# A change to a kernel

A Trainium2 kernel in raw Bass. Each change is traced through the code before it is run; then its result is given, and at the end why.

## The inputs

From the reference program:

~~~python
kernel_name = 'mk_vit_tower_d1_tok_img768_r4_f8819a'
~~~

The reference program's inputs, by name, type and shape:

~~~text
x: float32 [64, 3, 224, 224]
L0_tok_W: float32 [192, 768]
L0_tok_b: float32 [192]
L0_attn_W_attn: float32 [576, 192]
L0_attn_W_out: float32 [192, 192]
L0_attn_lambda_q1: float32 [8]
L0_attn_lambda_k1: float32 [8]
L0_attn_lambda_q2: float32 [8]
L0_attn_lambda_k2: float32 [8]
L0_ffn_gate_w: float32 [192, 4]
L0_ffn_gate_b: float32 [4]
L0_ffn_gate_center: float32 [4]
L0_ffn_w1: float32 [4, 192, 768]
L0_ffn_b1: float32 [4, 768]
L0_ffn_w2: float32 [4, 768, 192]
L0_ffn_b2: float32 [4, 192]
~~~

## The kernel

This version passes the check below. Parts that the changes do not touch are left out, as marked.

~~~python
import math
from contextlib import ExitStack
import concourse.bass as bass
from concourse import mybir
from concourse.alu_op_type import AluOpType as ALU
F32 = mybir.dt.float32
BF16 = mybir.dt.bfloat16
I32 = mybir.dt.int32
ACT = mybir.ActivationFunctionType
AX = mybir.AxisListType
IMAGES, CHANNELS, PIXELS, PATCH = 64, 3, 224, 16
SIDE = PIXELS // PATCH
TOK = SIDE * SIDE
N = IMAGES * TOK
IN = CHANNELS * PATCH * PATCH
D = 192
HEADS, SUBS, HD = 12, 2, 8
DV = SUBS * HD
E, HID = 4, 768
EPS = 1e-5
LAMBDA_INIT = 0.8 - 0.6 * math.exp(-0.3 * 12)
SCALE = 1.0 / math.sqrt(HD)
KD = 96
ND = D // KD
KI = IN // 128
DG = D + E
GT = 7
GTOK = GT * 128
GROUPS = N // GTOK
STEPS = 2 * GT
QKV_HALF = 3 * D // 2
PE_HEADS = 9
TILE = 512
SLOTS = TILE // 128
REGION = N + TILE
TILES = (N - E) // TILE + E
LEAST_TILES = -(-N // TILE)
SPARE = TILES - LEAST_TILES
SPARE_ROW = E * REGION
ALL_ROWS = SPARE_ROW + SPARE * TILE
ROW = D + E + 1
NO_TOKEN = 1 << 24
KH = HID // 128
def wait(engine, sem, value, passed=None):
    if isinstance(value, int):
        if value > 0:
            engine.wait_ge(sem, value)
        return
    engine.wait_ge(sem, value)
    if passed is not None:
        engine.sem_inc(passed, 1)
def prepare(nc, sem, c, a, passed):
    with ExitStack() as ctx:
        def sb(name, shape, dt=F32):
            return ctx.enter_context(nc.sbuf_tensor(name, shape, dt))
# ... lines 56 to 69 left out
        p_mean = ctx.enter_context(nc.psum_tensor("p_mean", [KD, 512], F32))
        p_fold = ctx.enter_context(nc.psum_tensor("p_fold", [128, 512], F32))
# ... lines 72 to 75 left out
        LOADS = 16 * 14
        with nc.Block() as block:
            @block.sync
            def _(sp):
                sp.dma_start(w_nat[:], a["tok_W"].rearrange("(k p) i -> p k i", k=ND)).then_inc(loaded, 16)
                sp.dma_start(wo_nat[:], a["W_out"].rearrange("(k p) i -> p k i", k=ND)).then_inc(loaded, 16)
                sp.dma_start(gate[:], a["gate_w"].rearrange("(k p) e -> p k e", k=ND)).then_inc(loaded, 16)
                sp.dma_start(bcol[:], a["tok_b_col"]).then_inc(loaded, 16)
                sp.dma_start(c["WT"][:, :, 0:D], a["tok_WT"].rearrange("(k p) h -> p k h", k=KI)).then_inc(loaded, 16)
                sp.dma_start(c["bias"][:, 0:D], a["tok_b"].partition_broadcast(128)).then_inc(loaded, 16)
                sp.dma_start(c["WqkvT"][:], a["W_attnT"].rearrange("(k p) f -> p k f", k=ND)).then_inc(loaded, 16)
                sp.dma_start(c["WoT"][:, :, 0:D], a["W_outT"].rearrange("(k p) f -> p k f", k=ND)).then_inc(loaded, 16)
                for i, name in enumerate(("lambda_q1", "lambda_k1", "lambda_q2", "lambda_k2")):
                    sp.dma_start(lam[:, i, :], a[name].partition_broadcast(128)).then_inc(loaded, 16)
                sp.dma_start(gbias[:, 0, :], a["gate_b"].partition_broadcast(128)).then_inc(loaded, 16)
                sp.dma_start(gbias[:, 1, :], a["gate_center"].partition_broadcast(128)).then_inc(loaded, 16)
            @block.gpsimd
            def _(pool):
                nc.gpsimd.memset(c["ident"][:], 0.0).then_inc(ids, 1)
                nc.gpsimd.memset(ones[:], 1.0).then_inc(ids, 1)
                nc.gpsimd.memset(c["ones_b"][:], 1.0).then_inc(ids, 1)
                pool.wait_ge(ids, 3)
                nc.gpsimd.affine_select(out=c["ident"][:], in_=c["ident"][:], compare_op=ALU.not_equal, fill=1.0,
                                        base=0, pattern=[[-1, 128]], channel_multiplier=1).then_inc(ids, 1)
                nc.gpsimd.affine_select(out=c["before"][:], in_=ones[:], compare_op=ALU.is_gt, fill=0.0,
                                        base=0, pattern=[[1, 128]], channel_multiplier=-1).then_inc(ids, 1)
                nc.gpsimd.iota(c["number"][:], pattern=[[128, GT]], base=0, channel_multiplier=1,
                               allow_small_or_imprecise_dtypes=True).then_inc(ids, 1)
                pool.wait_ge(ids, 6)
                for e in range(E):
                    nc.gpsimd.memset(c["next_row"][:, e:e + 1], float(e * REGION)).then_inc(made, 1)
# ... lines 107 to 135 left out
            def _(act):
                act.wait_ge(lam_step, 3)
                nc.scalar.activation(edots[:], dots[:], ACT.Exp).then_inc(lam_exp, 1)
            @block.tensor
            def _(pe):
                pe.wait_ge(loaded, LOADS)
                pe.wait_ge(mean_set, 1)
                for k in range(ND):
                    mm = nc.tensor.matmul(p_mean[:, 0:E], mean_w[:], gate[:, k, :], start=k == 0, stop=k == ND - 1)
                mm.then_inc(means, 1)
                pe.wait_ge(gate_less, 1)
                pe.wait_ge(rep_set, 1)
                pe.wait_ge(scaled, 2)
                jobs = ([(w_nat, i * 128, 128) for i in range(KI)] + [(wo_nat, i * KD, KD) for i in range(ND)]
                        + [(brep, 0, 128)])
                for j, (w, at, m) in enumerate(jobs):
                    for k in range(ND):
                        mm = nc.tensor.matmul(p_fold[0:m, j * E:(j + 1) * E], w[:, k, at:at + m], gate0[:, k, :],
                                              start=k == 0, stop=k == ND - 1)
                mm.then_inc(folded, 1)
def attend(nc, sem, c, a, dram, passed):
    PATCH_AT, STATS_AT = 0, 0
    NORM_AT, QKV_AT = 1, 1
    SCORE_AT = 2
    PROB_AT = 3
    AV_AT = 4
    SUM_AT = 5
    OUT_AT = 6
    H1_AT = 7
    GATE_AT = 8
    SCATTER_AT = 15
    with ExitStack() as ctx:
        def sb(name, shape, dt=F32):
            return ctx.enter_context(nc.sbuf_tensor("at_" + name, shape, dt))
        def ps(name, shape):
            return ctx.enter_context(nc.psum_tensor("at_" + name, shape, F32))
        x_sb = [sb(f"x_sb{i}", [128, KI, GTOK]) for i in range(2)]
        h0_sb = [sb(f"h0_sb{i}", [128, DG]) for i in range(GT)]
        neg_mean = [sb(f"neg_mean{i}", [128, 1]) for i in range(2)]
        squares = [sb(f"squares{i}", [128, 1]) for i in range(2)]
# ... lines 176 to 179 left out
        neg_half = sb("neg_half", [128, 1])
        xn = [sb(f"xn{i}", [128, D]) for i in range(2)]
        xnT = sb("xnT", [KD, ND, 128])
# ... lines 183 to 195 left out
        rows = [sb(f"rows{i}", [128, GT, ROW]) for i in range(2)]
# ... lines 197 to 209 left out
        place_c = sb("place_c", [128, GT, E])
        slot = [sb(f"slot{i}", [128, GT], I32) for i in range(2)]
        number = sb("number_f", [128, GT])
        p_h = ps("p_h", [128, 512])
        p_t = ps("p_t", [KD, ND, 256])
        p_qkv = ps("p_qkv", [128, 2, 512])
        p_y = ps("p_y", [128, 512])
        p_yT = ps("p_yT", [KD, ND, 256])
        p_o = ps("p_o", [128, 512])
        p_rank = ps("p_rank", [128, 512])
        x_loaded = [sem(f"x_loaded{i}") for i in range(2)]
        scattered = [sem(f"scattered{i}") for i in range(STEPS)]
        (patch_done, h0_done, mean_done, squares_done, eps_done, rstd_done, shift_done, xn_done, t_done, t_copied, qkv_done, qkv_copied,
         qk_done, score_done, top_done, less_done, exp_done, den_done, inv_done, neg_done, prob_done, weight_done,
# ... lines 224 to 226 left out
                "qkv_done", "qkv_copied", "qk_done", "score_done", "top_done", "less_done", "exp_done", "den_done",
                "inv_done", "neg_done", "prob_done", "weight_done", "av_done", "sum_done", "y_copied", "y_rest",
                "yt_done", "yt_copied", "out_done", "h1_done", "mean_h_done", "squares_h_done"))
        (eps_h_done, rstd_h_done, gate_step, gate_done, top_e, tied_done, first_done, chosen_f, chosen_done, rank_done,
         place_done, base_done, placed, slot_done, number_set, number_next, constants) = (
            sem(n) for n in (
                "eps_h_done", "rstd_h_done", "gate_step", "gate_done", "top_e", "tied_done", "first_done", "chosen_f",
# ... lines 234 to 236 left out
            def __init__(self, i, u, lag):
                self.i, self.u = i + (u - lag) // STEPS, (u - lag) % STEPS
                self.tile = self.i * STEPS + self.u
                self.there = not isinstance(self.i, int) or (self.i >= 0 and self.tile < N // 128)
                self.two = self.u % 2
                self.slot = self.u % GT
                self.half = self.u // GT
                self.group = self.i * 2 + self.half
                self.last = self.slot == GT - 1
        def loop(engine, step):
            for i in range(2):
                for u in range(STEPS):
                    step(i, u)
            with engine.Fori(2, GROUPS // 2) as i:
                for u in range(STEPS):
                    step(i, u)
            for t in range(SCATTER_AT):
                step(GROUPS // 2 + t // STEPS, t % STEPS)
        with nc.Block() as block:
            @block.sync
            def _(sp):
                def load(half, row):
                    for k in range(KI):
                        sp.dma_start(x_sb[half][:, k, :], a["xT"][k, :, bass.ds(row, GTOK)]).then_inc(x_loaded[half], 16)
                load(0, 0)
                load(1, GTOK)
                with sp.Fori(0, GROUPS // 2 - 1) as i:
                    row = [sp.snap(i * STEPS * 128 + (2 + n) * GTOK) for n in range(2)]
                    read = [sp.snap(i * STEPS + (1 + n) * GT) for n in range(2)]
                    for n in range(2):
                        wait(sp, patch_done, read[n], passed)
                        load(n, row[n])
            @block.tensor
            def _(pe):
                def step(i, u):
                    t = At(i, u, PATCH_AT)
                    if t.there:
                        if t.slot == 0:
                            pe.wait_ge(x_loaded[t.half], t.i * (16 * KI) + 16 * KI)
                        wait(pe, h0_done, t.tile)
                        for k in range(KI):
# ... lines 278 to 394 left out
            def _(dve):
# ... lines 396 to 481 left out
                def put(t):
# ... lines 483 to 488 left out
                    nc.vector.tensor_tensor(c["next_row"][:], p_rank[:, GT * E:(GT + 1) * E], c["next_row"][:],
                                            ALU.add).then_inc(base_done, 1)
                    nc.vector.tensor_tensor(place_c[:], place[:], chosen[:], ALU.mult).then_inc(placed, 1)
                    dve.wait_ge(placed, g + 1)
                    with nc.allow_low_precision(reason="sums of whole numbers below 2^24"):
                        nc.vector.tensor_reduce(slot[t.half][:], place_c[:], AX.X, ALU.add).then_inc(slot_done, 1)
                dve.wait_ge(constants, 1 + E)
                loop(dve, step)
            @block.gpsimd
            def _(pool):
                def inverse_std(squares, eps_out, out, eps_sem, out_sem, count):
                    nc.gpsimd.tensor_scalar(eps_out, squares, 1.0 / D, EPS, ALU.mult, ALU.add).then_inc(eps_sem, 1)
                    wait(pool, eps_sem, count, passed)
                    nc.gpsimd.tensor_tensor(out, eps_out, neg_half[:].broadcast_to(list(eps_out.shape)),
                                            ALU.pow).then_inc(out_sem, 1)
                def step(i, u):
# ... lines 505 to 547 left out
                    if t.there:
# ... lines 549 to 555 left out
                        nc.gpsimd.indirect_dma_start(dram["rows"][0:ALL_ROWS, :],
                                                     bass.IndirectOffsetOnAxis(ap=slot[t.half][:, t.slot:t.slot + 1], axis=0),
                                                     rows[t.half][:, t.slot, :], None).then_inc(scattered[t.u], 16)
                nc.gpsimd.memset(neg_half[:], -0.5).then_inc(constants, 1)
                for e in range(E):
                    nc.gpsimd.memset(order[:, :, e:e + 1], float(E - e)).then_inc(constants, 1)
                nc.gpsimd.tensor_copy(number[:], c["number"][:]).then_inc(number_next, 1)
                pool.wait_ge(constants, 1 + E)
                loop(pool, step)
                for u in range(STEPS):
                    pool.wait_ge(scattered[u], 16 * (GROUPS // 2))
def experts(nc, sem, c, a, dram, out, passed):
    with ExitStack() as ctx:
        def sb(name, shape, dt=F32):
            return ctx.enter_context(nc.sbuf_tensor("experts_" + name, shape, dt))
        def ps(name, p=128):
            return ctx.enter_context(nc.psum_tensor("experts_" + name, [p, 512], F32))
        pad = sb("pad", [128, SLOTS, ROW])
        region = sb("region", [1, E])
        filled = sb("filled", [1, E])
        limit = sb("limit", [1, LEAST_TILES])
        over = sb("over", [1, E, LEAST_TILES])
        tiles_to = sb("tiles_to", [1, E])
        tiles_of = sb("tiles_of", [1, E])
        index = sb("index", [1, TILES])
        ended = sb("ended", [1, TILES, E])
        ended_t = sb("ended_t", [1, TILES, E])
        which = sb("which", [1, TILES])
        before = sb("before_t", [1, TILES])
        offset = sb("offset", [1, TILES])
        first_row = sb("first_row", [1, TILES])
        expert_i = sb("expert_i", [1, TILES], I32)
        row_i = sb("row_i", [1, TILES], I32)
        fill_i = sb("fill_i", [1, E], I32)
        x_in = [sb(f"x_in{u}", [128, SLOTS, ROW]) for u in range(2)]
        w1 = [sb(f"w1_{u}", [KD, ND, HID]) for u in range(2)]
        w2 = [sb(f"w2_{u}", [128, KH, D]) for u in range(2)]
        b1 = [sb(f"b1_{u}", [128, KH]) for u in range(2)]
        b2 = [sb(f"b2_{u}", [128, D]) for u in range(2)]
        h1b2 = [sb(f"h1b2_{u}", [128, SLOTS, D]) for u in range(2)]
        token = [sb(f"token{u}", [128, SLOTS], I32) for u in range(2)]
        stats = sb("stats_e", [128, SLOTS, 6])
# ... lines 598 to 600 left out
        neg_half = sb("neg_half_e", [128, 1])
        xn = [sb(f"xn_e{u}", [128, SLOTS, D]) for u in range(2)]
        xnT = [sb(f"xnT_e{u}", [KD, ND, TILE]) for u in range(2)]
        hT = sb("hT", [128, KH, TILE])
        y_out = [sb(f"y_out{u}", [128, SLOTS, D]) for u in range(2)]
        p_t = [ps(f"p_te{k}", KD) for k in range(ND)]
        p_h = [ps(f"p_he{i}") for i in range(4)]
        p_o = [ps(f"p_oe{i}") for i in range(2)]
        x_loaded = [sem(f"e_x_loaded{u}") for u in range(2)]
        w_loaded = [sem(f"e_w_loaded{u}") for u in range(2)]
        written = [sem(f"e_written{u}") for u in range(2)]
        names = ("pad_set", "iota_set", "table_step", "table_done", "padded", "stats_done", "mv_done", "eps_done",
                 "rstd_done", "xn_done", "t_done", "t_copied", "up_done", "gelu_done", "down_done", "y_done",
                 "h1b2_done", "token_done", "half_set")
        (pad_set, iota_set, table_step, table_done, padded, stats_done, mv_done, eps_done, rstd_done, xn_done, t_done,
         t_copied, up_done, gelu_done, down_done, y_done, h1b2_done, token_done, half_set) = (sem("e_" + n) for n in names)
        XL, WL = 16, 16 * 4
        def loop(engine, step):
            for j in range(2):
                step(j, j)
            with engine.Fori(1, TILES // 2 - 1) as i:
                for u in range(2):
                    step(i * 2 + u, u)
            for j in range(TILES - 2, TILES):
                step(j, j % 2)
        def later(j, n=1):
            return not isinstance(j, int) or j + n < TILES
        def round_of(j, u, per):
            return (j - u) * (per // 2) + per
        with nc.Block() as block:
            @block.sync
            def _(sp):
                def load(u, row, expert):
                    sp.dma_start(x_in[u][:], dram["rows"][bass.ds(row, TILE), :].rearrange("(p i) d -> p i d", p=128))\
                        .then_inc(x_loaded[u], 16)
                    for dst, src in ((w1[u][:], a["w1"][bass.ds(expert, 1)].rearrange("o (k p) f -> p (o k) f", k=ND)),
                                     (w2[u][:], a["w2"][bass.ds(expert, 1)].rearrange("o (k p) f -> p (o k) f", k=KH)),
                                     (b1[u][:], a["b1T"][bass.ds(expert, 1)].rearrange("o p k -> (o p) k")),
                                     (b2[u][:], a["b2"][bass.ds(expert, 1)].rearrange("o d -> (o d)").partition_broadcast(128))):
                        sp.dma_start(dst, src).then_inc(w_loaded[u], 16)
                def tile_of(j):
                    return (sp.value_load(row_i[0:1, bass.ds(j, 1)], min_val=0, max_val=ALL_ROWS - TILE),
                            sp.value_load(expert_i[0:1, bass.ds(j, 1)], min_val=0, max_val=E - 1))
                sp.wait_ge(table_done, 3)
                sp.wait_ge(pad_set, 1)
                for t in range(SPARE):
                    sp.dma_start(dram["rows"][SPARE_ROW + t * TILE:SPARE_ROW + (t + 1) * TILE, :]
                                 .rearrange("(p i) d -> p i d", p=128), pad[:]).then_inc(padded, 16)
                for e in range(E):
                    row = sp.value_load(fill_i[0:1, e:e + 1], min_val=0, max_val=ALL_ROWS - TILE)
                    sp.dma_start(dram["rows"][bass.ds(row, TILE), :].rearrange("(p i) d -> p i d", p=128),
                                 pad[:]).then_inc(padded, 16)
                sp.wait_ge(padded, 16 * (SPARE + E))
                for j in range(2):
                    load(j, *tile_of(j))
                with sp.Fori(0, TILES // 2 - 1) as i:
                    for u in range(2):
                        row, expert = tile_of(i * 2 + (2 + u))
                        downs = sp.snap(i * (2 * SLOTS) + (1 + u) * SLOTS)
                        tokens = sp.snap(i * 2 + (1 + u))
                        wait(sp, down_done, downs, passed)
                        wait(sp, token_done, tokens, passed)
                        load(u, row, expert)
            @block.gpsimd
            def _(pool):
                nc.gpsimd.memset(pad[:, :, 0:DG], 0.0)
                nc.gpsimd.memset(neg_half[:], -0.5)
                nc.gpsimd.memset(pad[:, :, DG:ROW], float(NO_TOKEN)).then_inc(pad_set, 1)
                nc.gpsimd.iota(limit[:], pattern=[[TILE, LEAST_TILES]], base=0, channel_multiplier=0,
                               allow_small_or_imprecise_dtypes=True).then_inc(iota_set, 1)
                nc.gpsimd.iota(index[:], pattern=[[1, TILES]], base=0, channel_multiplier=0,
                               allow_small_or_imprecise_dtypes=True).then_inc(iota_set, 1)
                nc.gpsimd.iota(region[:], pattern=[[REGION, E]], base=0, channel_multiplier=0,
                               allow_small_or_imprecise_dtypes=True).then_inc(iota_set, 1)
                pool.wait_ge(pad_set, 1)
                def normal(j, u):
                    wait(pool, mv_done, SLOTS * (j + 1), passed)
                    wait(pool, xn_done, SLOTS * j, passed)
                    nc.gpsimd.tensor_scalar(veps[:], mv[:, :, 1], EPS, None, ALU.add).then_inc(eps_done, 1)
                    wait(pool, eps_done, j + 1, passed)
                    nc.gpsimd.tensor_tensor(rstd[:], veps[:], neg_half[:].broadcast_to([128, SLOTS]),
                                            ALU.pow).then_inc(rstd_done, 1)
                    pool.wait_ge(w_loaded[u], round_of(j, u, WL))
                    if not (isinstance(j, int) and j < 2):
                        wait(pool, written[u], (j - u) * (8 * SLOTS), passed)
                    nc.gpsimd.tensor_tensor(h1b2[u][:], x_in[u][:, :, 0:D],
                                            b2[u][:].unsqueeze(1).broadcast_to([128, SLOTS, D]),
                                            ALU.add).then_inc(h1b2_done, 1)
                    nc.gpsimd.tensor_copy(token[u][:], x_in[u][:, :, DG]).then_inc(token_done, 1)
                def step(j, u):
                    if later(j):
                        normal(j + 1, 1 - u)
                    wait(pool, token_done, j + 1, passed)
                    for i in range(SLOTS):
                        wait(pool, y_done, SLOTS * j + i + 1, passed)
                        nc.gpsimd.indirect_dma_start(out, bass.IndirectOffsetOnAxis(ap=token[u][:, i:i + 1], axis=0),
                                                     y_out[u][:, i, :], None, bounds_check=N - 1,
                                                     oob_is_err=False).then_inc(written[u], 16)
                normal(0, 0)
                loop(pool, step)
                for u in range(2):
                    pool.wait_ge(written[u], 16 * SLOTS * (TILES // 2))
            @block.vector
            def _(dve):
                done = [0]
                def then(ins):
                    done[0] += 1
                    ins.then_inc(table_step, 1)
                    dve.wait_ge(table_step, done[0])
                dve.wait_ge(iota_set, 3)
                rows = c["next_row"][0:1, :]
                nc.vector.tensor_copy(fill_i[:], rows).then_inc(table_done, 1)
                then(nc.vector.tensor_tensor(filled[:], rows, region[:], ALU.subtract))
                then(nc.vector.tensor_tensor(over[:], filled[:].unsqueeze(2).broadcast_to([1, E, LEAST_TILES]),
                                             limit[:].unsqueeze(1).broadcast_to([1, E, LEAST_TILES]), ALU.is_gt))
                then(nc.vector.reduce_sum(tiles_of[:], over[:], AX.X))
                then(nc.vector.tensor_copy(tiles_to[:, 0:1], tiles_of[:, 0:1]))
                for e in range(1, E):
                    then(nc.vector.tensor_tensor(tiles_to[:, e:e + 1], tiles_to[:, e - 1:e], tiles_of[:, e:e + 1], ALU.add))
                ends = tiles_to[:].unsqueeze(1).broadcast_to([1, TILES, E])
                then(nc.vector.tensor_tensor(ended[:], index[:].unsqueeze(2).broadcast_to([1, TILES, E]), ends, ALU.is_ge))
                then(nc.vector.reduce_sum(which[:], ended[:], AX.X))
                then(nc.vector.tensor_tensor(ended_t[:], ended[:], ends, ALU.mult))
                then(nc.vector.reduce_max(before[:], ended_t[:], AX.X))
                then(nc.vector.tensor_tensor(offset[:], index[:], before[:], ALU.subtract))
                then(nc.vector.tensor_scalar(first_row[:], which[:], float(REGION), None, ALU.mult))
                nc.vector.scalar_tensor_tensor(out=row_i[:], in0=offset[:], scalar=float(TILE), in1=first_row[:],
                                               op0=ALU.mult, op1=ALU.add).then_inc(table_done, 1)
                nc.vector.tensor_scalar(expert_i[:], which[:], float(E - 1), None, ALU.min).then_inc(table_done, 1)
                def normal(j, u):
                    wait(dve, x_loaded[u], round_of(j, u, XL))
                    for i in range(SLOTS):
                        nc.vector.bn_stats(stats[:, i, :], x_in[u][:, i, 0:D]).then_inc(stats_done, 1)
                    wait(dve, eps_done, j)
                    wait(dve, stats_done, SLOTS * (j + 1), passed)
                    for i in range(SLOTS):
                        nc.vector.bn_aggr(mv[:, i, :], stats[:, i, :]).then_inc(mv_done, 1)
                    dve.wait_ge(rstd_done, j + 1)
                    for i in range(SLOTS):
                        nc.vector.tensor_scalar(xn[u][:, i, :], x_in[u][:, i, 0:D], mv[:, i, 0:1], rstd[:, i:i + 1],
                                                ALU.subtract, ALU.mult).then_inc(xn_done, 1)
                def step(j, u):
                    if later(j):
                        normal(j + 1, 1 - u)
                    dve.wait_ge(h1b2_done, j + 1)
                    if not (isinstance(j, int) and j < 2):
                        dve.wait_ge(written[u], (j - u) * (8 * SLOTS))
                    for i in range(SLOTS):
                        dve.wait_ge(down_done, SLOTS * j + i + 1)
                        nc.vector.tensor_tensor(y_out[u][:, i, :], p_o[i % 2][:, 0:D], h1b2[u][:, i, :],
                                                ALU.add).then_inc(y_done, 1)
                normal(0, 0)
                loop(dve, step)
            @block.scalar
            def _(act):
                def copy_t(j, u):
                    for k in range(ND):
                        act.wait_ge(t_done, ND * j + k + 1)
                        nc.scalar.copy(xnT[u][:, k, :], p_t[k][:]).then_inc(t_copied, 1)
                def step(j, u):
                    for m in range(KH):
                        act.wait_ge(up_done, KH * j + m + 1)
                        if m == 0:
                            act.wait_ge(w_loaded[u], round_of(j, u, WL))
                        nc.scalar.activation(hT[:, m, :], p_h[(KH * u + m) % 4][:], ACT.Gelu,
                                             bias=b1[u][:, m:m + 1]).then_inc(gelu_done, 1)
                    if later(j):
                        copy_t(j + 1, 1 - u)
                copy_t(0, 0)
                loop(act, step)
            @block.tensor
            def _(pe):
                def transposes(j, u):
                    pe.wait_ge(xn_done, SLOTS * (j + 1))
                    wait(pe, t_copied, ND * j)
                    for k in range(ND):
                        for i in range(SLOTS):
                            mm = nc.tensor.transpose(p_t[k][:, i * 128:(i + 1) * 128], xn[u][:, i, k * KD:(k + 1) * KD],
                                                     c["ident"][:])
                        mm.then_inc(t_done, 1)
                def step(j, u):
                    pe.wait_ge(w_loaded[u], round_of(j, u, WL))
                    pe.wait_ge(t_copied, ND * (j + 1))
                    for m in range(KH):
                        wait(pe, gelu_done, KH * j + m - 3)
                        for k in range(ND):
                            mm = nc.tensor.matmul(p_h[(KH * u + m) % 4][:], w1[u][:, k, m * 128:(m + 1) * 128],
                                                  xnT[u][:, k, :], start=k == 0, stop=k == ND - 1)
                        mm.then_inc(up_done, 1)
                    if later(j):
                        transposes(j + 1, 1 - u)
                    pe.wait_ge(gelu_done, KH * (j + 1))
                    for i in range(SLOTS):
                        wait(pe, y_done, SLOTS * j + i - 1)
                        for k in range(KH):
                            mm = nc.tensor.matmul(p_o[i % 2][:, 0:D], hT[:, k, i * 128:(i + 1) * 128], w2[u][:, k, :],
                                                  start=k == 0, stop=k == KH - 1)
                        mm.then_inc(down_done, 1)
                transposes(0, 0)
                loop(pe, step)
def build(nc, a, out):
    dram = {"rows": nc.dram_tensor("rows", [ALL_ROWS, ROW], F32, kind="Internal").ap()}
    with ExitStack() as ctx:
        def sb(name, shape, dt=F32):
            return ctx.enter_context(nc.sbuf_tensor(name, shape, dt))
        def in_phase(stack):
            return lambda name: stack.enter_context(nc.semaphore(name))
        c = {
            "ident": sb("ident", [128, 128]),
            "before": sb("before", [128, 128], BF16),
            "ones_b": sb("ones_b", [128, 128], BF16),
            "number": sb("number", [128, GT]),
            "next_row": sb("next_row", [128, E]),
# ... lines 814 to 816 left out
            "WoT": sb("WoT", [KD, ND, DG]),
            "neg_lambda": sb("neg_lambda", [128, 1]),
            "gbias": sb("gbias_c", [128, E]),
        }
        passed = ctx.enter_context(nc.semaphore("passed"))
        for phase in (lambda sem: prepare(nc, sem, c, a, passed), lambda sem: attend(nc, sem, c, a, dram, passed), lambda sem: experts(nc, sem, c, a, dram, out, passed)):
            with ExitStack() as stack:
                phase(in_phase(stack))
def kernel(x, L0_tok_W, L0_tok_b, L0_attn_W_attn, L0_attn_W_out, L0_attn_lambda_q1, L0_attn_lambda_k1,
# ... lines 826 to 847 left out
    a = {k: nc.dram_tensor(k, list(v.shape), mybir.dt.from_np(v.dtype), kind="ExternalInput").ap()
         for k, v in arrays.items()}
    out = nc.dram_tensor("out", [N, D], F32, kind="ExternalOutput").ap()
# ... lines 851 to 854 left out
~~~

## The check

Each version is built for the chip and then run in the instruction-level simulator with its race detector on. The run must end, and the outputs must be finite and agree with the reference within bounds. A version can fail by a data race, a semaphore race, a deadlock, NaN or inf, wrong values, a read of memory that it has not written, or a refusal by the build. The simulator fills memory that was never written with NaN and refuses most reads of bytes that still belong to an earlier tile.

## Change 1, to the kernel above

~~~diff
--- before.py
+++ after.py
@@ -29,8 +29,8 @@
 GROUPS = N // GTOK
 STEPS = 2 * GT
 QKV_HALF = 3 * D // 2
-PE_HEADS = 9
-TILE = 512
+PE_HEADS = 8
+TILE = 384
 SLOTS = TILE // 128
 REGION = N + TILE
 TILES = (N - E) // TILE + E
@@ -89,6 +89,8 @@
                     sp.dma_start(lam[:, i, :], a[name].partition_broadcast(128)).then_inc(loaded, 16)
                 sp.dma_start(gbias[:, 0, :], a["gate_b"].partition_broadcast(128)).then_inc(loaded, 16)
                 sp.dma_start(gbias[:, 1, :], a["gate_center"].partition_broadcast(128)).then_inc(loaded, 16)
+                for half in range(2):
+                    load_patches(sp, c, a, half, half * GTOK)
             @block.gpsimd
             def _(pool):
                 nc.gpsimd.memset(c["ident"][:], 0.0).then_inc(ids, 1)
@@ -153,6 +155,9 @@
                         mm = nc.tensor.matmul(p_fold[0:m, j * E:(j + 1) * E], w[:, k, at:at + m], gate0[:, k, :],
                                               start=k == 0, stop=k == ND - 1)
                 mm.then_inc(folded, 1)
+def load_patches(sp, c, a, half, row):
+    for k in range(KI):
+        sp.dma_start(c["x_sb"][half][:, k, :], a["xT"][k, :, bass.ds(row, GTOK)]).then_inc(c["x_loaded"][half], 16)
 def attend(nc, sem, c, a, dram, passed):
     PATCH_AT, STATS_AT = 0, 0
     NORM_AT, QKV_AT = 1, 1
@@ -169,7 +174,7 @@
             return ctx.enter_context(nc.sbuf_tensor("at_" + name, shape, dt))
         def ps(name, shape):
             return ctx.enter_context(nc.psum_tensor("at_" + name, shape, F32))
-        x_sb = [sb(f"x_sb{i}", [128, KI, GTOK]) for i in range(2)]
+        x_sb, x_loaded = c["x_sb"], c["x_loaded"]
         h0_sb = [sb(f"h0_sb{i}", [128, DG]) for i in range(GT)]
         neg_mean = [sb(f"neg_mean{i}", [128, 1]) for i in range(2)]
         squares = [sb(f"squares{i}", [128, 1]) for i in range(2)]
@@ -210,6 +215,21 @@
         place_c = sb("place_c", [128, GT, E])
         slot = [sb(f"slot{i}", [128, GT], I32) for i in range(2)]
         number = sb("number_f", [128, GT])
+        pad = sb("pad", [128, SLOTS, ROW])
+        region = sb("region", [1, E])
+        filled = sb("filled", [1, E])
+        limit = sb("limit", [1, LEAST_TILES])
+        over = sb("over", [1, E, LEAST_TILES])
+        tiles_to = sb("tiles_to", [1, E])
+        tiles_of = sb("tiles_of", [1, E])
+        index = sb("index", [1, TILES])
+        ended = sb("ended", [1, TILES, E])
+        ended_t = sb("ended_t", [1, TILES, E])
+        which = sb("which", [1, TILES])
+        before = sb("before_t", [1, TILES])
+        offset = sb("offset", [1, TILES])
+        first_row = sb("first_row", [1, TILES])
+        expert_i, row_i, fill_i = c["expert_i"], c["row_i"], c["fill_i"]
         p_h = ps("p_h", [128, 512])
         p_t = ps("p_t", [KD, ND, 256])
         p_qkv = ps("p_qkv", [128, 2, 512])
@@ -217,7 +237,6 @@
         p_yT = ps("p_yT", [KD, ND, 256])
         p_o = ps("p_o", [128, 512])
         p_rank = ps("p_rank", [128, 512])
-        x_loaded = [sem(f"x_loaded{i}") for i in range(2)]
         scattered = [sem(f"scattered{i}") for i in range(STEPS)]
         (patch_done, h0_done, mean_done, squares_done, eps_done, rstd_done, shift_done, xn_done, t_done, t_copied, qkv_done, qkv_copied,
          qk_done, score_done, top_done, less_done, exp_done, den_done, inv_done, neg_done, prob_done, weight_done,
@@ -227,6 +246,8 @@
                 "qkv_done", "qkv_copied", "qk_done", "score_done", "top_done", "less_done", "exp_done", "den_done",
                 "inv_done", "neg_done", "prob_done", "weight_done", "av_done", "sum_done", "y_copied", "y_rest",
                 "yt_done", "yt_copied", "out_done", "h1_done", "mean_h_done", "squares_h_done"))
+        pad_set, iota_set, table_step, table_done, padded = (
+            sem(n) for n in ("pad_set", "iota_set", "table_step", "table_done", "padded"))
         (eps_h_done, rstd_h_done, gate_step, gate_done, top_e, tied_done, first_done, chosen_f, chosen_done, rank_done,
          place_done, base_done, placed, slot_done, number_set, number_next, constants) = (
             sem(n) for n in (
@@ -255,17 +276,24 @@
         with nc.Block() as block:
             @block.sync
             def _(sp):
-                def load(half, row):
-                    for k in range(KI):
-                        sp.dma_start(x_sb[half][:, k, :], a["xT"][k, :, bass.ds(row, GTOK)]).then_inc(x_loaded[half], 16)
-                load(0, 0)
-                load(1, GTOK)
                 with sp.Fori(0, GROUPS // 2 - 1) as i:
                     row = [sp.snap(i * STEPS * 128 + (2 + n) * GTOK) for n in range(2)]
                     read = [sp.snap(i * STEPS + (1 + n) * GT) for n in range(2)]
                     for n in range(2):
                         wait(sp, patch_done, read[n], passed)
-                        load(n, row[n])
+                        load_patches(sp, c, a, n, row[n])
+                sp.wait_ge(table_done, 3)
+                sp.wait_ge(pad_set, 2)
+                for t in range(SPARE):
+                    sp.dma_start(dram["rows"][SPARE_ROW + t * TILE:SPARE_ROW + (t + 1) * TILE, :]
+                                 .rearrange("(p i) d -> p i d", p=128), pad[:]).then_inc(padded, 16)
+                for e in range(E):
+                    row = sp.value_load(fill_i[0:1, e:e + 1], min_val=0, max_val=ALL_ROWS - TILE)
+                    sp.dma_start(dram["rows"][bass.ds(row, TILE), :].rearrange("(p i) d -> p i d", p=128),
+                                 pad[:]).then_inc(padded, 16)
+                for j in range(2):
+                    load_weights(sp, c, a, j, expert_of(sp, c, j))
+                sp.wait_ge(padded, 16 * (SPARE + E))
             @block.tensor
             def _(pe):
                 def step(i, u):
@@ -494,6 +522,32 @@
                         nc.vector.tensor_reduce(slot[t.half][:], place_c[:], AX.X, ALU.add).then_inc(slot_done, 1)
                 dve.wait_ge(constants, 1 + E)
                 loop(dve, step)
+                done = [0]
+                def then(ins):
+                    done[0] += 1
+                    ins.then_inc(table_step, 1)
+                    dve.wait_ge(table_step, done[0])
+                dve.wait_ge(iota_set, 3)
+                dve.wait_ge(base_done, GROUPS)
+                next_row = c["next_row"][0:1, :]
+                nc.vector.tensor_copy(fill_i[:], next_row).then_inc(table_done, 1)
+                then(nc.vector.tensor_tensor(filled[:], next_row, region[:], ALU.subtract))
+                then(nc.vector.tensor_tensor(over[:], filled[:].unsqueeze(2).broadcast_to([1, E, LEAST_TILES]),
+                                             limit[:].unsqueeze(1).broadcast_to([1, E, LEAST_TILES]), ALU.is_gt))
+                then(nc.vector.reduce_sum(tiles_of[:], over[:], AX.X))
+                then(nc.vector.tensor_copy(tiles_to[:, 0:1], tiles_of[:, 0:1]))
+                for e in range(1, E):
+                    then(nc.vector.tensor_tensor(tiles_to[:, e:e + 1], tiles_to[:, e - 1:e], tiles_of[:, e:e + 1], ALU.add))
+                ends = tiles_to[:].unsqueeze(1).broadcast_to([1, TILES, E])
+                then(nc.vector.tensor_tensor(ended[:], index[:].unsqueeze(2).broadcast_to([1, TILES, E]), ends, ALU.is_ge))
+                then(nc.vector.reduce_sum(which[:], ended[:], AX.X))
+                then(nc.vector.tensor_tensor(ended_t[:], ended[:], ends, ALU.mult))
+                then(nc.vector.reduce_max(before[:], ended_t[:], AX.X))
+                then(nc.vector.tensor_tensor(offset[:], index[:], before[:], ALU.subtract))
+                then(nc.vector.tensor_scalar(first_row[:], which[:], float(REGION), None, ALU.mult))
+                nc.vector.scalar_tensor_tensor(out=row_i[:], in0=offset[:], scalar=float(TILE), in1=first_row[:],
+                                               op0=ALU.mult, op1=ALU.add).then_inc(table_done, 1)
+                nc.vector.tensor_scalar(expert_i[:], which[:], float(E - 1), None, ALU.min).then_inc(table_done, 1)
             @block.gpsimd
             def _(pool):
                 def inverse_std(squares, eps_out, out, eps_sem, out_sem, count):
@@ -556,6 +610,15 @@
                         nc.gpsimd.indirect_dma_start(dram["rows"][0:ALL_ROWS, :],
                                                      bass.IndirectOffsetOnAxis(ap=slot[t.half][:, t.slot:t.slot + 1], axis=0),
                                                      rows[t.half][:, t.slot, :], None).then_inc(scattered[t.u], 16)
+                nc.gpsimd.memset(pad[:, :, 0:DG], 0.0).then_inc(pad_set, 1)
+                nc.gpsimd.memset(pad[:, :, DG:ROW], float(NO_TOKEN)).then_inc(pad_set, 1)
+                nc.gpsimd.iota(limit[:], pattern=[[TILE, LEAST_TILES]], base=0, channel_multiplier=0,
+                               allow_small_or_imprecise_dtypes=True).then_inc(iota_set, 1)
+                nc.gpsimd.iota(index[:], pattern=[[1, TILES]], base=0, channel_multiplier=0,
+                               allow_small_or_imprecise_dtypes=True).then_inc(iota_set, 1)
+                nc.gpsimd.iota(region[:], pattern=[[REGION, E]], base=0, channel_multiplier=0,
+                               allow_small_or_imprecise_dtypes=True).then_inc(iota_set, 1)
+                pool.wait_ge(iota_set, 3)
                 nc.gpsimd.memset(neg_half[:], -0.5).then_inc(constants, 1)
                 for e in range(E):
                     nc.gpsimd.memset(order[:, :, e:e + 1], float(E - e)).then_inc(constants, 1)
@@ -564,34 +627,25 @@
                 loop(pool, step)
                 for u in range(STEPS):
                     pool.wait_ge(scattered[u], 16 * (GROUPS // 2))
+def first_row_of(sp, c, j):
+    return sp.value_load(c["row_i"][0:1, bass.ds(j, 1)], min_val=0, max_val=ALL_ROWS - TILE)
+def expert_of(sp, c, j):
+    return sp.value_load(c["expert_i"][0:1, bass.ds(j, 1)], min_val=0, max_val=E - 1)
+def load_weights(sp, c, a, u, expert):
+    one = bass.ds(expert, 1)
+    for dst, src in ((c["w1"][u][:], a["w1"][one].rearrange("o (k p) f -> p (o k) f", k=ND)),
+                     (c["w2"][u][:], a["w2"][one].rearrange("o (k p) f -> p (o k) f", k=KH)),
+                     (c["b1"][u][:], a["b1T"][one].rearrange("o p k -> (o p) k")),
+                     (c["b2"][u][:], a["b2"][one].rearrange("o d -> (o d)").partition_broadcast(128))):
+        sp.dma_start(dst, src).then_inc(c["w_loaded"][u], 16)
 def experts(nc, sem, c, a, dram, out, passed):
     with ExitStack() as ctx:
         def sb(name, shape, dt=F32):
             return ctx.enter_context(nc.sbuf_tensor("experts_" + name, shape, dt))
         def ps(name, p=128):
             return ctx.enter_context(nc.psum_tensor("experts_" + name, [p, 512], F32))
-        pad = sb("pad", [128, SLOTS, ROW])
-        region = sb("region", [1, E])
-        filled = sb("filled", [1, E])
-        limit = sb("limit", [1, LEAST_TILES])
-        over = sb("over", [1, E, LEAST_TILES])
-        tiles_to = sb("tiles_to", [1, E])
-        tiles_of = sb("tiles_of", [1, E])
-        index = sb("index", [1, TILES])
-        ended = sb("ended", [1, TILES, E])
-        ended_t = sb("ended_t", [1, TILES, E])
-        which = sb("which", [1, TILES])
-        before = sb("before_t", [1, TILES])
-        offset = sb("offset", [1, TILES])
-        first_row = sb("first_row", [1, TILES])
-        expert_i = sb("expert_i", [1, TILES], I32)
-        row_i = sb("row_i", [1, TILES], I32)
-        fill_i = sb("fill_i", [1, E], I32)
         x_in = [sb(f"x_in{u}", [128, SLOTS, ROW]) for u in range(2)]
-        w1 = [sb(f"w1_{u}", [KD, ND, HID]) for u in range(2)]
-        w2 = [sb(f"w2_{u}", [128, KH, D]) for u in range(2)]
-        b1 = [sb(f"b1_{u}", [128, KH]) for u in range(2)]
-        b2 = [sb(f"b2_{u}", [128, D]) for u in range(2)]
+        w1, w2, b1, b2, w_loaded = c["w1"], c["w2"], c["b1"], c["b2"], c["w_loaded"]
         h1b2 = [sb(f"h1b2_{u}", [128, SLOTS, D]) for u in range(2)]
         token = [sb(f"token{u}", [128, SLOTS], I32) for u in range(2)]
         stats = sb("stats_e", [128, SLOTS, 6])
@@ -607,12 +661,11 @@
         p_h = [ps(f"p_he{i}") for i in range(4)]
         p_o = [ps(f"p_oe{i}") for i in range(2)]
         x_loaded = [sem(f"e_x_loaded{u}") for u in range(2)]
-        w_loaded = [sem(f"e_w_loaded{u}") for u in range(2)]
         written = [sem(f"e_written{u}") for u in range(2)]
-        names = ("pad_set", "iota_set", "table_step", "table_done", "padded", "stats_done", "mv_done", "eps_done",
+        names = ("stats_done", "mv_done", "eps_done",
                  "rstd_done", "xn_done", "t_done", "t_copied", "up_done", "gelu_done", "down_done", "y_done",
                  "h1b2_done", "token_done", "half_set")
-        (pad_set, iota_set, table_step, table_done, padded, stats_done, mv_done, eps_done, rstd_done, xn_done, t_done,
+        (stats_done, mv_done, eps_done, rstd_done, xn_done, t_done,
          t_copied, up_done, gelu_done, down_done, y_done, h1b2_done, token_done, half_set) = (sem("e_" + n) for n in names)
         XL, WL = 16, 16 * 4
         def loop(engine, step):
@@ -630,49 +683,24 @@
         with nc.Block() as block:
             @block.sync
             def _(sp):
-                def load(u, row, expert):
+                def load_rows(u, row):
                     sp.dma_start(x_in[u][:], dram["rows"][bass.ds(row, TILE), :].rearrange("(p i) d -> p i d", p=128))\
                         .then_inc(x_loaded[u], 16)
-                    for dst, src in ((w1[u][:], a["w1"][bass.ds(expert, 1)].rearrange("o (k p) f -> p (o k) f", k=ND)),
-                                     (w2[u][:], a["w2"][bass.ds(expert, 1)].rearrange("o (k p) f -> p (o k) f", k=KH)),
-                                     (b1[u][:], a["b1T"][bass.ds(expert, 1)].rearrange("o p k -> (o p) k")),
-                                     (b2[u][:], a["b2"][bass.ds(expert, 1)].rearrange("o d -> (o d)").partition_broadcast(128))):
-                        sp.dma_start(dst, src).then_inc(w_loaded[u], 16)
-                def tile_of(j):
-                    return (sp.value_load(row_i[0:1, bass.ds(j, 1)], min_val=0, max_val=ALL_ROWS - TILE),
-                            sp.value_load(expert_i[0:1, bass.ds(j, 1)], min_val=0, max_val=E - 1))
-                sp.wait_ge(table_done, 3)
-                sp.wait_ge(pad_set, 1)
-                for t in range(SPARE):
-                    sp.dma_start(dram["rows"][SPARE_ROW + t * TILE:SPARE_ROW + (t + 1) * TILE, :]
-                                 .rearrange("(p i) d -> p i d", p=128), pad[:]).then_inc(padded, 16)
-                for e in range(E):
-                    row = sp.value_load(fill_i[0:1, e:e + 1], min_val=0, max_val=ALL_ROWS - TILE)
-                    sp.dma_start(dram["rows"][bass.ds(row, TILE), :].rearrange("(p i) d -> p i d", p=128),
-                                 pad[:]).then_inc(padded, 16)
-                sp.wait_ge(padded, 16 * (SPARE + E))
                 for j in range(2):
-                    load(j, *tile_of(j))
+                    load_rows(j, first_row_of(sp, c, j))
                 with sp.Fori(0, TILES // 2 - 1) as i:
                     for u in range(2):
-                        row, expert = tile_of(i * 2 + (2 + u))
+                        row, expert = first_row_of(sp, c, i * 2 + (2 + u)), expert_of(sp, c, i * 2 + (2 + u))
                         downs = sp.snap(i * (2 * SLOTS) + (1 + u) * SLOTS)
                         tokens = sp.snap(i * 2 + (1 + u))
                         wait(sp, down_done, downs, passed)
                         wait(sp, token_done, tokens, passed)
-                        load(u, row, expert)
+                        load_rows(u, row)
+                        load_weights(sp, c, a, u, expert)
             @block.gpsimd
             def _(pool):
-                nc.gpsimd.memset(pad[:, :, 0:DG], 0.0)
-                nc.gpsimd.memset(neg_half[:], -0.5)
-                nc.gpsimd.memset(pad[:, :, DG:ROW], float(NO_TOKEN)).then_inc(pad_set, 1)
-                nc.gpsimd.iota(limit[:], pattern=[[TILE, LEAST_TILES]], base=0, channel_multiplier=0,
-                               allow_small_or_imprecise_dtypes=True).then_inc(iota_set, 1)
-                nc.gpsimd.iota(index[:], pattern=[[1, TILES]], base=0, channel_multiplier=0,
-                               allow_small_or_imprecise_dtypes=True).then_inc(iota_set, 1)
-                nc.gpsimd.iota(region[:], pattern=[[REGION, E]], base=0, channel_multiplier=0,
-                               allow_small_or_imprecise_dtypes=True).then_inc(iota_set, 1)
-                pool.wait_ge(pad_set, 1)
+                nc.gpsimd.memset(neg_half[:], -0.5).then_inc(half_set, 1)
+                pool.wait_ge(half_set, 1)
                 def normal(j, u):
                     wait(pool, mv_done, SLOTS * (j + 1), passed)
                     wait(pool, xn_done, SLOTS * j, passed)
@@ -702,31 +730,6 @@
                     pool.wait_ge(written[u], 16 * SLOTS * (TILES // 2))
             @block.vector
             def _(dve):
-                done = [0]
-                def then(ins):
-                    done[0] += 1
-                    ins.then_inc(table_step, 1)
-                    dve.wait_ge(table_step, done[0])
-                dve.wait_ge(iota_set, 3)
-                rows = c["next_row"][0:1, :]
-                nc.vector.tensor_copy(fill_i[:], rows).then_inc(table_done, 1)
-                then(nc.vector.tensor_tensor(filled[:], rows, region[:], ALU.subtract))
-                then(nc.vector.tensor_tensor(over[:], filled[:].unsqueeze(2).broadcast_to([1, E, LEAST_TILES]),
-                                             limit[:].unsqueeze(1).broadcast_to([1, E, LEAST_TILES]), ALU.is_gt))
-                then(nc.vector.reduce_sum(tiles_of[:], over[:], AX.X))
-                then(nc.vector.tensor_copy(tiles_to[:, 0:1], tiles_of[:, 0:1]))
-                for e in range(1, E):
-                    then(nc.vector.tensor_tensor(tiles_to[:, e:e + 1], tiles_to[:, e - 1:e], tiles_of[:, e:e + 1], ALU.add))
-                ends = tiles_to[:].unsqueeze(1).broadcast_to([1, TILES, E])
-                then(nc.vector.tensor_tensor(ended[:], index[:].unsqueeze(2).broadcast_to([1, TILES, E]), ends, ALU.is_ge))
-                then(nc.vector.reduce_sum(which[:], ended[:], AX.X))
-                then(nc.vector.tensor_tensor(ended_t[:], ended[:], ends, ALU.mult))
-                then(nc.vector.reduce_max(before[:], ended_t[:], AX.X))
-                then(nc.vector.tensor_tensor(offset[:], index[:], before[:], ALU.subtract))
-                then(nc.vector.tensor_scalar(first_row[:], which[:], float(REGION), None, ALU.mult))
-                nc.vector.scalar_tensor_tensor(out=row_i[:], in0=offset[:], scalar=float(TILE), in1=first_row[:],
-                                               op0=ALU.mult, op1=ALU.add).then_inc(table_done, 1)
-                nc.vector.tensor_scalar(expert_i[:], which[:], float(E - 1), None, ALU.min).then_inc(table_done, 1)
                 def normal(j, u):
                     wait(dve, x_loaded[u], round_of(j, u, XL))
                     for i in range(SLOTS):
@@ -747,7 +750,7 @@
                         dve.wait_ge(written[u], (j - u) * (8 * SLOTS))
                     for i in range(SLOTS):
                         dve.wait_ge(down_done, SLOTS * j + i + 1)
-                        nc.vector.tensor_tensor(y_out[u][:, i, :], p_o[i % 2][:, 0:D], h1b2[u][:, i, :],
+                        nc.vector.tensor_tensor(y_out[u][:, i, :], p_o[(SLOTS * u + i) % 2][:, 0:D], h1b2[u][:, i, :],
                                                 ALU.add).then_inc(y_done, 1)
                 normal(0, 0)
                 loop(dve, step)
@@ -756,13 +759,13 @@
                 def copy_t(j, u):
                     for k in range(ND):
                         act.wait_ge(t_done, ND * j + k + 1)
-                        nc.scalar.copy(xnT[u][:, k, :], p_t[k][:]).then_inc(t_copied, 1)
+                        nc.scalar.copy(xnT[u][:, k, :], p_t[k][:, 0:TILE]).then_inc(t_copied, 1)
                 def step(j, u):
                     for m in range(KH):
                         act.wait_ge(up_done, KH * j + m + 1)
                         if m == 0:
                             act.wait_ge(w_loaded[u], round_of(j, u, WL))
-                        nc.scalar.activation(hT[:, m, :], p_h[(KH * u + m) % 4][:], ACT.Gelu,
+                        nc.scalar.activation(hT[:, m, :], p_h[(KH * u + m) % 4][:, 0:TILE], ACT.Gelu,
                                              bias=b1[u][:, m:m + 1]).then_inc(gelu_done, 1)
                     if later(j):
                         copy_t(j + 1, 1 - u)
@@ -784,7 +787,7 @@
                     for m in range(KH):
                         wait(pe, gelu_done, KH * j + m - 3)
                         for k in range(ND):
-                            mm = nc.tensor.matmul(p_h[(KH * u + m) % 4][:], w1[u][:, k, m * 128:(m + 1) * 128],
+                            mm = nc.tensor.matmul(p_h[(KH * u + m) % 4][:, 0:TILE], w1[u][:, k, m * 128:(m + 1) * 128],
                                                   xnT[u][:, k, :], start=k == 0, stop=k == ND - 1)
                         mm.then_inc(up_done, 1)
                     if later(j):
@@ -793,7 +796,7 @@
                     for i in range(SLOTS):
                         wait(pe, y_done, SLOTS * j + i - 1)
                         for k in range(KH):
-                            mm = nc.tensor.matmul(p_o[i % 2][:, 0:D], hT[:, k, i * 128:(i + 1) * 128], w2[u][:, k, :],
+                            mm = nc.tensor.matmul(p_o[(SLOTS * u + i) % 2][:, 0:D], hT[:, k, i * 128:(i + 1) * 128], w2[u][:, k, :],
                                                   start=k == 0, stop=k == KH - 1)
                         mm.then_inc(down_done, 1)
                 transposes(0, 0)
@@ -817,6 +820,16 @@
             "WoT": sb("WoT", [KD, ND, DG]),
             "neg_lambda": sb("neg_lambda", [128, 1]),
             "gbias": sb("gbias_c", [128, E]),
+            "x_sb": [sb(f"x_sb{i}", [128, KI, GTOK]) for i in range(2)],
+            "x_loaded": [ctx.enter_context(nc.semaphore(f"x_loaded{i}")) for i in range(2)],
+            "expert_i": sb("expert_i", [1, TILES], I32),
+            "row_i": sb("row_i", [1, TILES], I32),
+            "fill_i": sb("fill_i", [1, E], I32),
+            "w1": [sb(f"w1_{u}", [KD, ND, HID]) for u in range(2)],
+            "w2": [sb(f"w2_{u}", [128, KH, D]) for u in range(2)],
+            "b1": [sb(f"b1_{u}", [128, KH]) for u in range(2)],
+            "b2": [sb(f"b2_{u}", [128, D]) for u in range(2)],
+            "w_loaded": [ctx.enter_context(nc.semaphore(f"w_loaded{u}")) for u in range(2)],
         }
         passed = ctx.enter_context(nc.semaphore("passed"))
         for phase in (lambda sem: prepare(nc, sem, c, a, passed), lambda sem: attend(nc, sem, c, a, dram, passed), lambda sem: experts(nc, sem, c, a, dram, out, passed)):
~~~

### Trace

1. The hunks in order.
 - Constants: `PE_HEADS` 9 to 8, `TILE` 512 to 384. `SLOTS`, `REGION`, `TILES`, `SPARE` and `ALL_ROWS` follow.
 - `prepare` sync: 12 patch DMAs into `c["x_sb"]`, counted on `c["x_loaded"]`.
 - New `load_patches`; `attend` takes `x_sb` and `x_loaded` from `c`.
 - `attend` gains `pad`, the table buffers and five semaphores.
 - `attend` sync: initial loads gone; pad writes to `dram["rows"]` and the first two weight loads added.
 - `attend` vector: the tile table after its loop. `attend` gpsimd: pad memsets and three iotas before its loop.
 - New `first_row_of`, `expert_of`, `load_weights`.
 - `experts`: those pieces removed; `half_set` used; `p_o` index now `(SLOTS * u + i) % 2`; `[:, 0:TILE]` on `p_t` and `p_h`.
 - `build`: new entries of `c`.

2. Constants. N = 64 * 196 = 12544. `TILES` = 12540 // 384 + 4 = 32 + 4 = 36, even, as `TILES // 2` needs. `LEAST_TILES` = 33, `SPARE` = 3, `REGION` = 12928, `SPARE_ROW` = 51712, `ALL_ROWS` = 52864. The worst split needs at most 36 tiles, the least 33. Tile 35 with 33 used has `which` = 4 and offset 2, so row 51712 + 768 = 52480 = `ALL_ROWS - TILE`, exactly the `max_val`. A fill at `next_row[e]` of at most e * 12928 + 12544 ends at (e + 1) * 12928, the region's edge.

3. `PE_HEADS`. Its uses are in left-out lines. It is below `HEADS` = 12, and no printed line fixes it; nothing is decided from it.

4. `prepare` patches. Each half gets KI = 6 DMAs, 96 increments. Tensor waits `x_loaded[t.half] >= t.i * 96 + 96`; at i = 0 that is 96, supplied by `prepare`; at i = 6 it is 672 = 7 * 96, with six more loads from `sp.Fori(0, 6)`. Could a refill overwrite unread patches? At loop i = 0, n = 0 the wait is `patch_done >= 7`, the seven tiles of group 0, before row 1792 is loaded. At i = 5, n = 1 it is 70 + 14 = 84, and the row is 8960 + 2688 = 11648, group 13, the last. `x_sb` and its semaphores sit in `c`, entered before `prepare`, so the bytes outlive the phase. `LOADS` stays 16 * 14, since the new DMAs count elsewhere.

5. `attend` gpsimd additions. Two memsets increment `pad_set` to 2, and sync waits for 2. Three iotas reach `iota_set` 3, awaited by gpsimd itself and by vector. `number`, `order` and `neg_half` keep their waits. GpSimd writing SBUF is legal.

6. `attend` vector table. Does it read the final `next_row`? `put` adds 1 to `base_done` per group, and `dve.wait_ge(base_done, GROUPS)` asks for 14, all groups. Vector's own loop has issued every put before that wait, so it can end. Each later step goes through `then`, which waits for its own increment. `row_i` reads `offset` and `first_row`, both awaited; `expert_i` reads `which`, awaited. The Trainium skill's Vector page says back-to-back operations do not make a read after write safe; these waits meet that. `table_done` gets exactly 3, all from vector.

7. `attend` sync tail. `fill_i` and `expert_i` are read after `table_done >= 3`. Weight loads go to `c["w1"]` and its neighbours, which no printed `attend` line touches. `padded` is awaited at 16 * (3 + 4) = 112, the number of increments issued, so `pad` may be reused in the next phase.

8. Question: do the pad writes meet scatters still in flight? Removing them from `experts` removes the block end, preceded by gpsimd's `scattered[u]` waits, that ordered them. Now sync waits only for `table_done` and `pad_set`. Vector can finish its table while gpsimd issues the last group's scatters, so overlap in time is possible.
 By address: a scatter writes rows given by `slot`, numbers already taken in a region, below the final `next_row[e]`. A fill writes from the final `next_row[e]` upward; spare pads start at 51712, above every region. The rows are disjoint, including for the last group, because the final counts include it. The left-out rank lines hold the exact slot formula, but the original program also depends on rows from `next_row` on being free.
 The scatter's declared destination is `dram["rows"][0:ALL_ROWS, :]`. A detector taking that whole range would see an overlap. In the printed kernel many scatters with separate `scattered` semaphores share that range. By actual bytes there is no conflict. The risk remains.

9. Reads of `rows` in `experts`. `load_rows` follows the end of `attend`, where gpsimd waited all `scattered` at 16 * 7 and sync waited `padded`. Rows below `next_row` come from scatters, the next 384 from pads, and spare tiles from pads, so no unwritten row is read.

10. Weights in `experts`. For j = 0 and 1, `w_loaded[u]` is awaited at 64, supplied by four DMAs in `attend`. At j = 2 the wait is 2 * 32 + 64 - 0 = 128, the second load. At j = 35, u = 1: 34 * 32 + 64 = 1152 = 18 * 64. Reload waits at i = 0, u = 0: `down_done >= 3` and `token_done >= 1`, tile 0 complete. At i = 16, u = 1: 96 + 6 = 102 = 3 * 34, tile 33 complete.

11. Odd `SLOTS`. Global slot 3j + i uses bank (3u + i) % 2; since j and u have the same parity, banks alternate: tile 0 uses 0, 1, 0 and tile 1 uses 1, 0, 1. Tensor waits `y_done >= 3j + i - 1`, the slot two before, the previous holder. At j = 1, i = 0 it waits for 2, so slot 1, bank 1, was read. Vector uses the same index, and `tensor_tensor` has one PSUM input. Tensor's `p_h` index (6u + m) % 4 matches 6j + m modulo 4, untouched by `SLOTS`.

12. Widths. `p_t` and `p_h` are 512 wide; the written and read part is 384 in each, and `xnT` and `hT` have `TILE` columns. Three transposes fill columns 0 to 383 before `t_done`. A 384-column fp32 output stays in one 2 KiB bank. `written` waits (j - u) * 24; at j = 2 that is 48 = 16 * 3, and the closing wait is 48 * 18.

13. `neg_half` in `experts` now has `half_set` between memset and use. The removed `iota_set` and `pad_set` waits guarded only moved buffers.

14. Space. `x_sb` moves without growth for `attend`. The weights add 12288 + 9216 + 48 + 1536 = 23088 bytes per partition; `pad` adds 2364, plus about 2 KiB of tables. `attend`'s total cannot be formed from the printed lines. In `experts`, 43008 bytes of `x_sb` remain beside smaller tiles, far from the limit by the printed buffers. PSUM allocation is unchanged.

15. Weighing. Counts, banks and bounds agree at first, middle and last trips. The riskiest new access is the pad write beside the last scatters; disjoint rows, from the final `next_row` awaited by `dve.wait_ge(base_done, GROUPS)`, close it by address. Residual risks are the treatment of the scatter's declared range and the unseen `attend` space. A pass is forecast.

Verdict before the run: it passes the check (chance of passing: 68 in 100).

### Result

The version passed the check.

## Why change 1 passed

A near version failed with a data race:

~~~text
PsumBankConflict: PSUM bank conflict (core 0): PE WRITE(experts_p_oe0) and the earlier DVE READ(experts_p_oe0) both use PSUM bank 6, partitions 0-31, and nothing orders them: the earlier instruction is DVE instruction #1579 and engine PE is only synchronized with DVE instructions through #1578.
Prior Instruction I-6430 : DVE TensorTensor wait:S[e_down_done]>=105 out=[dt.float32@experts_y_out0_set+384:[[576, 128], [1, 192]]] in=[dt.float32@experts_p_oe0_set:[[512, 128], [1, 192]], dt.float32@experts_h1b2_0_set+384:[[576, 128], [1, 192]]] op=AluOpType.add  update:S[e_y_done]++1
[cut]
~~~

From that version to this one:

~~~diff
--- before.py
+++ after.py
@@ -751,5 +751,5 @@
                     for i in range(SLOTS):
                         dve.wait_ge(down_done, SLOTS * j + i + 1)
-                        nc.vector.tensor_tensor(y_out[u][:, i, :], p_o[i % 2][:, 0:D], h1b2[u][:, i, :],
+                        nc.vector.tensor_tensor(y_out[u][:, i, :], p_o[(SLOTS * u + i) % 2][:, 0:D], h1b2[u][:, i, :],
                                                 ALU.add).then_inc(y_done, 1)
                 normal(0, 0)
@@ -797,5 +797,5 @@
                         wait(pe, y_done, SLOTS * j + i - 1)
                         for k in range(KH):
-                            mm = nc.tensor.matmul(p_o[i % 2][:, 0:D], hT[:, k, i * 128:(i + 1) * 128], w2[u][:, k, :],
+                            mm = nc.tensor.matmul(p_o[(SLOTS * u + i) % 2][:, 0:D], hT[:, k, i * 128:(i + 1) * 128], w2[u][:, k, :],
                                                   start=k == 0, stop=k == KH - 1)
                         mm.then_inc(down_done, 1)
~~~

The place that could most easily have broken is the two-bank rotation of `p_o` once `TILE = 384` makes `SLOTS` 3. PE waits `wait(pe, y_done, SLOTS * j + i - 1)`, so every slot up to two back has been read. That is enough only if neighbouring slots alternate banks, across tile ends too.

With `p_o[(SLOTS * u + i) % 2]` they do. Tile 34 (u = 0) uses banks 0, 1, 0 and tile 35 uses 1, 0, 1. Slot 0 of tile 35 waits for `y_done` 104; bank 1 was last read by slot 1 of tile 34, whose increment makes 104.

The near version had `p_o[i % 2]` on both engines. Its message names the DVE read with `S[e_down_done]>=105`: 3 * 34 + 2 + 1, tile 34 slot 2, on `experts_p_oe0`. The later PE write is likely tile 35 slot 0. It also takes bank 0 and waits for 104, while that read raises `y_done` to 105. This fits "through #1578" against #1579.

The deciding rule, that two engines' accesses to one bank and partitions need an order, comes from the message. The Trainium skill's PSUM page states it per bank and quadrant. In the kernel before the change the same lines held because `SLOTS` was 4, and an even count keeps `i % 2` alternating across tiles.

The trace in hindsight. The forecast was right. Step 11 decided it: global slot parity against the two-back wait.

Step 13 is false in "guarded only moved buffers". The old `pool.wait_ge(pad_set, 1)` also stood between the `neg_half` memset and its use, ahead of the waits on `mv_done` and `eps_done` in `normal`, and `neg_half` stayed in `experts`; the wait on `half_set` now stands there.

Step 14 is false in "about 2 KiB of tables": the table buffers printed in `attend` sum to 2596 bytes on their partition, and `expert_i`, `row_i` and `fill_i` in `c` add 304.

Step 6 is false in "Each later step goes through `then`": the writes of `fill_i`, `row_i` and `expert_i` raise `table_done` instead. No later line of the table reads them and sync awaits `table_done` at 3, so the conclusion stands.

Steps 3, 6 and 8 rest partly on left-out lines. The pass settles that the `attend` space fits and that the checker accepts pad writes beside the scatters' declared range. It settles nothing about the chip.

To carry over. When a change makes the number of slots per tile odd, recheck a bank index that restarts each tile against a wait counted over all tiles, by listing the banks on both sides of a tile end.
